# A change to a kernel

A Trainium2 kernel in raw Bass. Each change is traced through the code before it is run; then its result is given, and at the end why.

## The inputs

From the reference program:

~~~python
kernel_name = 'mk_gnn_preln_d1_gnn_r8_98e71b'
_drawn_inputs = setup_inputs
def setup_inputs(seed: int=0):
    np.random.seed(seed)
    _w = jnp.asarray
    def _rec_inputs():
        import jax
        import jax.numpy as jnp
        _gk = jax.random.key(seed)
        x = -0.0005121 + 1.001 * jax.random.normal(jax.random.fold_in(_gk, 1), (12500, 64), jnp.float32)
        _s = jax.random.randint(jax.random.fold_in(_gk, 2), (100000,), 0, 12500, jnp.int32)
        _d = jax.random.randint(jax.random.fold_in(_gk, 3), (100000,), 0, 12500, jnp.int32)
        _loop = jnp.arange(12500, dtype=jnp.int32)
        src = jnp.concatenate([_s, _d, _loop])
        dst = jnp.concatenate([_d, _s, _loop])
        _o = jnp.argsort(dst, stable=True)
        src = src[_o]
        dst = dst[_o]
        edge_weight1 = jax.random.uniform(jax.random.fold_in(_gk, 12), (212500, 1), jnp.float32, 0.0, 0.999999)
        return (x, src, dst, edge_weight1)
    x, src, dst, edge_weight1 = _rec_inputs()
    def _L0_gnn_setup():
        import jax, jax.numpy as jnp
        import numpy as np
        N_NODES = 6250
        N_EDGES = 100000
        NODE_NF = 64
        HIDDEN_NF = 128
        def _linear_params(key, fan_in, fan_out):
            kw, kb = jax.random.split(key)
            bound = 1.0 / np.sqrt(fan_in)
            W = jax.random.uniform(kw, (fan_in, fan_out), minval=-bound, maxval=bound, dtype=jnp.float32)
            b = jax.random.uniform(kb, (fan_out,), minval=-bound, maxval=bound, dtype=jnp.float32)
            return (W, b)
        key = jax.random.key(seed)
        ks = jax.random.split(key, 8)
        h = jax.random.normal(ks[0], (N_NODES, NODE_NF), dtype=jnp.float32)
        row = jax.random.randint(ks[1], (N_EDGES,), 0, N_NODES)
        col = jax.random.randint(ks[2], (N_EDGES,), 0, N_NODES)
        dist = jax.random.uniform(ks[3], (N_EDGES, 1), dtype=jnp.float32)
        eW1, eb1 = _linear_params(ks[4], 2 * NODE_NF + 1, HIDDEN_NF)
        eW2, eb2 = _linear_params(ks[5], HIDDEN_NF, HIDDEN_NF)
        nW1, nb1 = _linear_params(ks[6], HIDDEN_NF + NODE_NF, HIDDEN_NF)
        nW2, nb2 = _linear_params(ks[7], HIDDEN_NF, NODE_NF)
        return {'h': h, 'row': row, 'col': col, 'dist': dist, 'eW1': eW1, 'eb1': eb1, 'eW2': eW2, 'eb2': eb2, 'nW1': nW1, 'nb1': nb1, 'nW2': nW2, 'nb2': nb2}
    _L0_gnn_all = _L0_gnn_setup()
    _L0_gnn_in = {k: v for k, v in _L0_gnn_all.items() if k in ('eW1', 'eb1', 'eW2', 'eb2', 'nW1', 'nb1', 'nW2', 'nb2')}
    del _L0_gnn_all
    return {'x': x, 'src': src, 'dst': dst, 'edge_weight1': edge_weight1, 'L0_gnn_eW1': _L0_gnn_in['eW1'], 'L0_gnn_eb1': _L0_gnn_in['eb1'], 'L0_gnn_eW2': _L0_gnn_in['eW2'], 'L0_gnn_eb2': _L0_gnn_in['eb2'], 'L0_gnn_nW1': _L0_gnn_in['nW1'], 'L0_gnn_nb1': _L0_gnn_in['nb1'], 'L0_gnn_nW2': _L0_gnn_in['nW2'], 'L0_gnn_nb2': _L0_gnn_in['nb2']}
def setup_inputs(seed=0):
    import zlib
    import numpy as np
    out = dict(_drawn_inputs(seed))
    spreads = {}
    factors = {'edge_weight1': 43.543, 'L0_gnn_eb1': 2.706, 'L0_gnn_nb1': 4.602}
    for name, (base, spread) in spreads.items():
        noise = np.random.default_rng([zlib.crc32(name.encode()), seed]).standard_normal(out[name].shape)
        drawn = base * np.exp(spread * noise) if base else spread * noise
        out[name] = jnp.asarray(drawn.astype(out[name].dtype))
    for name, factor in factors.items():
        out[name] = (out[name] * factor).astype(out[name].dtype)
    return out
~~~

## The kernel

This version passes the check below. Parts that the changes do not touch are left out, as marked.

~~~python
import concourse.bass as bass
from concourse import mybir
from contextlib import ExitStack
N, NF, HF = 12500, 64, 128
E = 212500
P = 128
NB = (N + P - 1) // P
NPAD = NB * P
LAST = N - (NB - 1) * P
NBIN = NB + 1
C = 1664
LASTC = E - (P - 1) * C
GC = 4
SC = 32
# ... lines 15 to 20 left out
U = 4
# ... lines 22 to 31 left out
POSB = 13
# ... lines 33 to 42 left out
FINAL = (E // P + 3) // U
TAIL = (FINAL + 1) // 8 * 8
NF2 = NFC + 1
assert (NG - 1) * U < E // P + NB <= NT and FINAL + NFC == NG - 1
def ge(eng, sem, val):
    if not isinstance(val, int) or val > 0:
        eng.wait_ge(sem, val)
def gnn(nc, x, src, dst, ew, eW1, eb1, eW2, eb2, nW1, nb1, nW2, nb2, out):
    fp32, bf16, i32, fp16 = mybir.dt.float32, mybir.dt.bfloat16, mybir.dt.int32, mybir.dt.float16
    ALU, ACT, AX = mybir.AluOpType, mybir.ActivationFunctionType, mybir.AxisListType
    ds = bass.ds
# ... lines 54 to 58 left out
    with ExitStack() as ctx:
        def sb(name, shape, dt):
            return ctx.enter_context(nc.sbuf_tensor(name, shape, dt))
# ... lines 62 to 64 left out
        iob = sb("iob", [P, P], bf16)
        pidx = sb("pidx", [P, 1], fp32)
        identf = sb("identf", [P, P], fp32)
        identb = sb("identb", [P, P], bf16)
# ... lines 69 to 74 left out
        LD = LATE[:, 0:ND * P // 2].bitcast(bf16).rearrange("p (k a) -> p k a", a=P)
# ... lines 76 to 88 left out
        eb1c = sb("eb1c", [HF, 1], fp32)
        nb1c = sb("nb1c", [HF, 1], fp32)
        nW1a = sb("nW1a", [NF, HF], fp32)
# ... lines 92 to 94 left out
        P3all = sb("P3", [P, 3 * NPAD], bf16)
        P3 = [P3all[:, q * NPAD:(q + 1) * NPAD] for q in range(3)]
# ... lines 97 to 103 left out
        AO = [part(o1 + k * GC * P // 2, GC * P // 2).bitcast(fp16).rearrange("p (c a) -> p c a", a=P) for k in range(4)]
        o1 += 2 * GC * P
        BV = [part(o1 + k * 4 * PW, 4 * PW).bitcast(fp16).rearrange("p (c n) -> p c n", n=PW) for k in range(3)]
# ... lines 107 to 109 left out
        HOT = SC * NBIN
# ... lines 111 to 114 left out
        OHS = sb("OHS", [P, 2 * HOT], bf16)
        OH = [t.rearrange("p (u b r) -> p u b r", r=4, b=NBIN) for t in (OHA, OHS[:, :])]
        TWv = P3all[:, 0:2 * C].bitcast(fp32)
        TWI = P3all[:, 0:2 * C].bitcast(i32)
        BKN, LO = (P3all[:, a * C:(a + 1) * C] for a in (2, 3))
        NH = C // HC
# ... lines 121 to 124 left out
        HD = (NBIN + 15) // 16
# ... lines 126 to 131 left out
        CNT = scratch(HD, NH * 8).bitcast(fp16).rearrange("p (s l) -> p s l", l=16)
        SPREAD = scratch(HD, 8 * P).bitcast(fp16).rearrange("p (l b) -> p l b", b=P)
        PICK = scratch(4 * HD, 2 * HD).bitcast(fp16)[:, 0:4 * HD]
# ... lines 135 to 147 left out
        OB = [t[:, HD * QC:].rearrange("p (l c) -> p l c", c=QC) for t in PLN]
        assert o1 + 2 * (HD + 16) * QC <= 3 * NPAD
# ... lines 150 to 154 left out
        assert o1 <= VO and HF % (16 * NPL) == 0
        GA = sb("GA", [P, 4 * U * HF], fp32)
        used = [0]
        def ga(shape, dt):
            o, used[0] = used[0], used[0] + shape[1]
            assert used[0] <= 4 * U * HF
# ... lines 161 to 183 left out
        CB = 7
        NCH = NB // CB
# ... lines 186 to 189 left out
        st = sb("st", [P, 4, CB], fp32)
# ... lines 191 to 196 left out
        BG = 4
        RW = [sb(f"RW{k}", [P, BG * U, 4], fp32) for k in range(2)]
        LI = [sb(f"LI{k}", [P, BG * U], i32) for k in range(2)]
        EW = [sb(f"EW{k}", [P, BG * U], i32) for k in range(2)]
# ... lines 201 to 215 stand in the diff
        DCI = ED[:, CH:CH + CHB]
        IOT = ED[:, 3584:3584 + NG]
        o1 = CH + CHB
        def ed(cols):
            nonlocal o1
            o1 += cols
            assert o1 <= 3584
# ... lines 223 to 227 left out
        MM = ed(CH // 2 + 1).bitcast(bf16)
# ... lines 229 to 233 left out
        assert o1 <= 3072
        SELC = ED[:, CH // 2:CH // 2 + 4 * CW].bitcast(bf16).rearrange("p (c b) -> p c b", b=CW)
        assert CH // 2 + 4 * CW <= CH
        banks = [ctx.enter_context(nc.psum_tensor(f"bk{i}", [P, 512], fp32)) for i in range(8)]
        TRb = banks[4][:, 256:512].bitcast(bf16)
# ... lines 239 to 250 stand in the diff
        s_rec = [sem(f"s_rec{k}") for k in range(2)]
        s_g = [sem(f"s_g{k}") for k in range(4 * U)]
        s_fx = [sem(f"s_fx{k}") for k in range(4)]
        s_fy = [sem(f"s_fy{k}") for k in range(6)]
# ... lines 255 to 257 left out
        def blocks(g, engine):
            return nc.values_load_multi_w_load_instructions(
                BT[0:1, ds(g * U, U)], engines=[engine], min_val=0, max_val=(NB - 1) * P,
                skip_runtime_bounds_check_because="BT is clipped to them when it is made")[1]
# ... lines 262 to 270 left out
        when = {x: n for n, x in enumerate(x for x in map(step, range(NSLOT)) if x)}
# ... lines 272 to 277 left out
        def bits_at(t):
            if ended(t) is not None:
                return 2 * ended(t)
            if ended(t - 5) is not None:
                return 2 * ended(t - 5) + 1
            return None
        def flip_at(t):
            for d in (2, 3):
                if t % 2 == OFF % 2 and bits_at(t - d) is not None:
                    return bits_at(t - d)
            return None
        def tiles(g):
            return E // P + NB - (NG - 1) * U if isinstance(g, int) and g == NG - 1 else U
        def node_steps(parts):
            at = {}
            for q in range(NCH):
                t0 = 24 + 30 * q
                for name, off, f in parts:
                    if off is None:
# ... lines 297 to 316 left out
        def _(e):
# ... lines 318 to 324 left out
            for k in range(16):
                e.dma_start(init_d.rearrange("(a p r) w -> a p (r w)", a=16, p=P)[k], INI).then_inc(s["zero"], 16)
# ... lines 327 to 345 left out
            def side(q):
                e.wait_ge(s[f"scat{q % 4}"], 16 * CHB * (q // 4 + 1))
                e.wait_ge(s["acc"], 16 * max(1, q - 2))
                e.dma_start(SIDE[q % 4][0:NB, :], rec_d[SIDE0 + q % 4 * P:SIDE0 + q % 4 * P + NB, :])\
# ... lines 350 to 364 left out
            rg = rows_d.rearrange("(g u p) w -> p g u w", p=P, u=BG * U)
            def load_rec(i, k):
                ge(e, s["ix"], i * 2 + (k - 1))
                e.dma_start(RW[k][:, :, :], rg[:, ds(i * 2 + k, 1), :, :].rearrange("p a u w -> p (a u) w"))\
# ... lines 369 to 371 left out
            with e.Fori(1, TAIL // (2 * BG)) as i:
                for k in range(2):
                    load_rec(i, k)
            def load_u(c):
                ge(e, s["fd"], c - 3)
                w, rows = size(c)
                e.dma_start(UR[c % 4][:, 0:w], u_d[:, c * 512:c * 512 + w]).then_inc(s_fx[c % 4], 16)
# ... lines 379 to 383 left out
            def store(c):
                e.wait_ge(s["fo"], c + 1)
                w, rows = size(c)
                e.dma_start(nodes(out, c), XR[c % 6][0:rows, :]).then_inc(s_out[c % 6], 16)
            left = list(range(TAIL // BG, NG // BG))
            for b in left[:2]:
# ... lines 390 to 395 stand in the diff
            for b in left[2:5]:
                load_rec(b // 2, b % 2)
            for c in range(NF2):
# ... lines 399 to 409 left out
        def _(e):
            e.memset(SRC[:, LASTC:C], NB * P).then_inc(s["ms"], 1)
# ... lines 412 to 439 left out
            e.wait_ge(s["zero"], 16 * 16)
# ... lines 441 to 450 left out
            def clear():
                e.wait_ge(s["ai"], 1)
                e.indirect_dma_start(rec_d, bass.IndirectOffsetOnAxis(ap=AIX[0:NB, 0:1], axis=0),
                                     SIDE[0][0:NB, :], None).then_inc(s["acc"], 16)
            def join(q):
                e.wait_ge(s[f"sd{q % 4}"], 16 * (q // 4 + 1))
                e.wait_ge(s["acc"], 16 * (q + 1))
                e.indirect_dma_start(rec_d, bass.IndirectOffsetOnAxis(ap=AIX[0:NB, q:q + 1], axis=0),
                                     SIDE[q % 4][0:NB, :], None, compute_op=ALU.add).then_inc(s["acc"], 16)
# ... lines 460 to 466 left out
                        scatter(q, c)
            e.wait_ge(s_hq[0], 32 * (NCH // 2))
            e.wait_ge(s_hq[1], 32 * (NCH // 2) + 16)
# ... lines 470 to 477 stand in the diff
                                         bass.IndirectOffsetOnAxis(ap=IX[g // BG % 2][:, k * U + u:k * U + u + 1], axis=0))\
                     .then_inc(s_g[k % 4 * U + u], 16)
            e.wait_ge(s["ix"], 1)
# ... lines 481 to 483 left out
        def _(e):
            own = [0]
            def link(ins):
                own[0] += 1
                ins.then_inc(s_v, 1)
                e.wait_ge(s_v, own[0])
            def mark(ins):
                own[0] += 1
                ins.then_inc(s_v, 1)
# ... lines 493 to 496 left out
            link(e.tensor_scalar(identf[:, :], iof[:, :], pidx[:, :], None, ALU.is_equal))
            link(e.tensor_scalar(cl[:, 0:1], pidx[:, :], -4.0, None, ALU.add))
            link(e.tensor_scalar(PICK, iof[0:4 * HD, 0:4 * HD], cl[0:4 * HD, 0:1], None, ALU.is_equal))
            e.tensor_tensor(PICK, identf[0:4 * HD, 0:4 * HD], PICK, ALU.subtract).then_inc(s["pk"], 1)
            li = Lf.bitcast(i32)
            link(e.tensor_copy(li, iof[:, :]))
            link(e.tensor_scalar(li, li, 19, MARK << 16, ALU.logical_shift_left, ALU.bitwise_or))
            e.tensor_copy(iob[:, :], Lf)
            e.tensor_scalar(identb[:, :], iof[:, :], pidx[:, :], None, ALU.is_equal)
            e.tensor_scalar(negb[:, :], iof[:, :], pidx[:, :], -1.0, ALU.is_equal, ALU.mult)
            e.tensor_scalar(Um[:, :], iof[:, :], pidx[:, :], None, ALU.is_le)
            e.tensor_scalar(NMI[:, :], iof[:, :], pidx[:, :], -float(2 << 22), ALU.is_equal, ALU.mult)
            link(e.tensor_scalar(Ls[:, :], iof[:, :], pidx[:, :], None, ALU.is_gt))
            for k in range(ND):
                ins = e.scalar_tensor_tensor(out=LD[:, k, :], in0=identf[:, :], scalar=float(1 << (POSB + k)),
                                             in1=Ls[:, :], op0=ALU.mult, op1=ALU.add)
            ins.then_inc(s["cm"], 1)
            e.wait_ge(s["es"], 48)
            for q in range(NQC):
# ... lines 516 to 524 left out
                for b in range(16):
                    ins = e.tensor_scalar(OB[q % 2][:, b, :], LO[:, cs], float(b), None, ALU.is_equal)
                ins.then_inc(s["o1"], 1)
            link(e.tensor_scalar(cl[:, 7:8], pidx[:, :], -16.0, None, ALU.mult))
            link(e.tensor_scalar(BOFF, iof[0:HD, :], cl[0:HD, 7:8], None, ALU.add))
            link(e.tensor_tensor(SPREAD, BOFF.rearrange("p (l b) -> p l b", l=1).broadcast_to([HD, 16, P]),
                                 iof[0:HD, 0:16].rearrange("p (l b) -> p l b", b=1).broadcast_to([HD, 16, P]),
                                 ALU.is_equal))
# ... lines 533 to 546 left out
            def onehot(b):
# ... lines 548 to 550 left out
                e.tensor_tensor(OH[i % 2][:, u:u + 2, :, :], iota_b, bk, ALU.is_equal).then_inc(s["o2"], 1)
# ... lines 552 to 687 left out
            def indexed(q):
                e.wait_ge(s["up"], q + 1)
                e.scalar_tensor_tensor(out=IDX[q % 4][:, :], in0=dsum[:, :], scalar=1.0, in1=DCI,
                                       op0=ALU.mult, op1=ALU.add).then_inc(s["dr"], 1)
            def tile_blocks(k, half):
                if half == 0:
                    if k:
                        link(e.tensor_scalar(cl[:, 6:7], cl[:, 6:7], -float(NG), None, ALU.add))
                    e.tensor_scalar(MT[0:NB, 0:NG], IOT[0:NB, :],
                                    cl[0:NB, 6:7], None, ALU.is_ge).then_inc(s["m"], 1)
# ... lines 698 to 715 left out
            def norm2(q, _):
                e.wait_ge(s["rt"], q + 1)
# ... lines 718 to 720 left out
            e.wait_ge(s["zero"], 16 * 16)
            for t in range(NR + OFF + 4):
# ... lines 723 to 727 left out
                elif t == 2:
                    addresses()
                elif t == 4:
                    differences()
                elif 6 <= t <= 18 and t % 2 == 0:
# ... lines 733 to 735 left out
                if bits_at(t) is not None:
# ... lines 737 to 751 left out
            for q in range(3):
                e.tensor_scalar(msk[:, q:q + 1], pidx[:, :], float(q), None, ALU.is_equal)
# ... lines 754 to 759 left out
            link(e.tensor_tensor(b2s[:, 0, :], b2s[:, 0, :], b2s[:, 1, :], ALU.add))
            link(e.tensor_tensor(b2s[:, 0, :], b2s[:, 0, :], b2s[:, 2, :], ALU.add))
            link(e.tensor_copy(B2[:, :, :], b2s[:, 0:1, :].broadcast_to([P, U, HF])))
# ... lines 763 to 765 left out
            e.memset(AGG[:, 0:16 * CW], 0.0).then_inc(s["ad"], 1)
            def decode(j, k, n, used=None):
                raw = RW[k].bitcast(i32)
                e.wait_ge(s_rec[k], n * 16 + 16)
                if used is not None:
                    e.wait_ge(s["oh"], used)
                    e.wait_ge(s["st"], used)
# ... lines 773 to 778 left out
                e.tensor_scalar(IX[k][:, :], raw[:, :, 1], 13, MARK - 1, ALU.logical_shift_right, ALU.bitwise_and)
                e.wait_ge(s["dk"], j * 2 + 2)
                e.scalar_tensor_tensor(out=EW[k][:, :], in0=raw[:, :, 0], scalar=13, in1=LOWS[k][:, :],
                                       op0=ALU.logical_shift_left, op1=ALU.bitwise_or).then_inc(s["ix"], 1)
# ... lines 783 to 794 stand in the diff
                for u in range(tiles(i * 8 + k)):
                    w = k % BG * U + u
                    e.wait_ge(s_g[k % 4 * U + u], i * 32 + (k // 4 * 16 + 16))
                    ins = e.scalar_tensor_tensor(out=G[k % 4 * U + u], in0=c_bc[:, :], scalar=ew[:, w:w + 1],
# ... lines 799 to 805 stand in the diff
                    e.tensor_tensor(AGG[:, ds(v, P)], banks[6 + k % 2][:, u * P:(u + 1) * P],
                                    AGG[:, ds(v, P)], ALU.add).then_inc(s["ad"], 1)
            decode(0, 0, 0)
            decode(1, 1, 0)
# ... lines 810 to 827 stand in the diff
                e.wait_ge(s_fy[c % 6], 16 * (c // 6 + 1))
                e.tensor_tensor(t, t, nb2_bc[0:rows, :].rearrange("p (a f) -> p a f", a=1).broadcast_to([rows, 4, NF]),
                                ALU.add).then_inc(s["fb"], 1)
            def hidden(c):
                w, rows = size(c)
                e.wait_ge(s["fz"], c + 1)
                e.wait_ge(s_fx[c % 4], 16 * (c // 4 + 1))
                u = UR[c % 4][:, 0:w]
                e.tensor_tensor(u, banks[1 + c % 2 * 2][:, 0:w], u, ALU.add).then_inc(s["fa"], 1)
            def finish(c):
                w, rows = size(c)
                t = XR[c % 6][0:rows, :]
                e.wait_ge(s["fu"], c + 1)
                e.wait_ge(s["fb"], c + 1)
                e.tensor_tensor(t, banks[5][0:rows, 0:4 * NF], t, ALU.add).then_inc(s["fo"], 1)
            for g in range(TAIL, FINAL + NF2 + 6):
# ... lines 844 to 850 left out
                if g - 2 < NG:
                    add(g - 2, (g - 2) % 4)
                if g % BG == BG - 1 and g // BG + 2 < NG // BG:
                    decode(g // BG + 2, g // BG % 2, g // (2 * BG) + 1, g + 1)
                if 0 <= c - 5 < NF2:
                    bias(c - 5)
# ... lines 857 to 859 left out
        def _(e):
# ... lines 861 to 867 left out
            def tally(h):
# ... lines 869 to 873 left out
                for m in range(4):
                    c = HC * h - q * QC + m * 4
                    last = e.matmul(banks[ring[f % 6]][0:4 * HD, h % 8 * 64:h % 8 * 64 + 64],
# ... lines 877 to 879 left out
                if h % 8 == 7:
                    last.then_inc(s["f1"], 1)
                elif h % (NH // NQC) == NH // NQC - 1:
                    last.then_inc(s["oq"], 1)
            def pick(f):
# ... lines 885 to 887 left out
                for j in range(4):
                    last = e.matmul(banks[4 - f % 2 * 2][0:HD, 0:P], PICK.rearrange("p (h j) -> p j h", j=4)[:, j, :], v[:, :, j],
                                    start=(j == 0), stop=(j == 3))
                last.then_inc(s["rr"], 1)
# ... lines 892 to 899 left out
            for l in range(16):
                last = e.matmul(banks[2][:, 0:NH], SPREAD[:, l, :], CNT[:, :, l], start=(l == 0), stop=(l == 15))
            last.then_inc(s["hc"], 1)
            e.wait_ge(s["x8"], 1)
            for k in range(2):
                last = e.transpose(XTb[:, k * P:(k + 1) * P], X8[:, k, :, :].rearrange("p c j -> p (c j)"), identb[:, :])
            last.then_inc(s["xt"], 1)
# ... lines 907 to 909 left out
            def ladder(i, u):
                z = banks[i % 2][:, 0:4 * NBIN]
                oh = OH[i % 2].rearrange("p u b r -> p u (b r)")
# ... lines 913 to 925 left out
            def place(v):
# ... lines 927 to 931 left out
                for k in range(GC):
                    last = e.matmul(PZ[q % 2], AO[v % 4][:, k, :], BV[v // 2 % 3][:, v % 2 * GC + k, :],
                                    start=(v % 8 == 0 and k == 0), stop=(v % 8 == 7 and k == GC - 1))
                last.then_inc(s["so"], 1)
            flipped, matched = [], [0]
            def flipbits(c):
# ... lines 938 to 941 left out
                for k in range(4):
                    last = e.transpose(TRb[:, k * P:(k + 1) * P],
                                       T16b[c % 2][:, 8 * k:8 * k + 8, :].rearrange("p c j -> p (c j)"), identb[:, :])
                last.then_inc(s["tr"], 1)
# ... lines 946 to 959 left out
            def chunks(q):
                e.wait_ge(s["mm"], q + 1)
                ge(e, s["up"], q - 1)
                for m in range(CHB):
                    z = DZ[q % 2][:, 3 * m:3 * m + 3]
                    e.matmul(z, MM[0:NBIN, 2 + m * P:2 + (m + 1) * P], dd3[0:NBIN, q, :], start=True, stop=False)
                    last = e.matmul(z, MM[0:NBIN, 1 + m * P:1 + (m + 1) * P], ee3[0:NBIN, q, :],
                                    start=False, stop=True)
                last.then_inc(s["dd"], 1)
            def flip(q, hb):
# ... lines 970 to 976 left out
                for b in range(4 * hb, min(CB, 4 * hb + 4)):
                    last = e.matmul(banks[5][0:NF, (b - 4 * hb) * P:(b - 4 * hb + 1) * P],
                                    H[q % 2][:, b, :], identf[:, :], start=True, stop=True)
                last.then_inc(s["t1"] if hb else s["hd"], 1)
# ... lines 981 to 987 left out
            def less1(q, b):
                B = q * CB + b
                e.wait_ge(s["qc"], B + 1)
                e.matmul(banks[5 + B % 2][:, 0:HF], negb[:, :], P3[0][:, HF * B:HF * (B + 1)], start=False, stop=True,
                         skip_group_check=True).then_inc(s["r1"], 1)
            def less2(q, b):
                B = q * CB + b
                e.wait_ge(s["p2c"], B + 1)
                e.matmul(banks[5 + B % 2][:, 0:HF], negb[:, :], P3[1][:, HF * B:HF * (B + 1)], start=False, stop=True,
                         skip_group_check=True).then_inc(s["r2"], 1)
            node = node_steps(((0, 6, lambda q, _: flip(q, 0)), (0, 9, lambda q, _: flip(q, 1)), (0, None, pq), (2, None, less1), (4, None, less2)))
            for t in range(NR + OFF + 4):
# ... lines 1000 to 1012 left out
                if flip_at(t) is not None:
# ... lines 1014 to 1027 left out
                if NSLOT < t <= NSLOT + 12 and (t - NSLOT - 1) % 3 == 0:
                    k = (t - NSLOT - 1) // 3
                    e.wait_ge(s["m"], k + 1)
                    e.matmul(banks[0][0:1, 0:NG], ones[0:NB, 0:1],
                             MT[0:NB, 0:NG],
# ... lines 1033 to 1100 stand in the diff
                ge(e, s["fa"], c - 1)
                e.matmul(banks[1 + c % 2 * 2][:, 0:w], nW1b[:, :], AGG[:, c * 512:c * 512 + w], start=True, stop=True)\
                 .then_inc(s["fz"], 1)
            def outer(c):
                w, rows = size(c)
                e.wait_ge(s["fd"], c + 1)
                ge(e, s["fo"], c)
                hid = F1[c % 3][:, 0:w].rearrange("p (n j) -> p j n", j=4)
                for j in range(4):
# ... lines 1110 to 1128 stand in the diff
        def _(e):
            e.wait_ge(s["ms"], 3)
            e.wait_ge(s["es"], 48)
            ewf = ew.rearrange("n a -> (n a)")
# ... lines 1133 to 1135 left out
            def sums(f):
                e.wait_ge(s["f1"], f + 1)
                ge(e, s["rr"], f - 1)
                e.activation(SUMS[f % 2], banks[(0, 1, 3, 5, 6, 7)[f % 6]][0:4 * HD, :], ACT.Copy).then_inc(s["sm"], 1)
            def cnt(f):
                e.wait_ge(s["rr"], f + 1)
                e.activation(CNT[:, 8 * f:8 * f + 8, :].rearrange("p s l -> p (s l)"), banks[4 - f % 2 * 2][0:HD, 0:P],
                             ACT.Copy).then_inc(s["cs"], 1)
            def base(i):
                e.wait_ge(s["dq"], 1)
                ge(e, s["bi"], i)
                for r in range(4):
                    e.activation(DG[:, :].rearrange("p (b r) -> p b r", r=4)[:, :, r], identf[:, 0:NBIN], ACT.Copy,
                                 scale=lbR[:, 4 * i + r:4 * i + r + 1]).then_inc(s["lbb"], 1)
            def select():
                e.wait_ge(s["xt"], 1)
                for c in range(8):
                    e.activation(SELR[:, c // GC, c % GC, :], XTb[:, 0:P], ACT.Copy, scale=DLT[:, c:c + 1]).then_inc(s["sl"], 1)
                    e.activation(SELC[:, c, :], XTb[:, P:P + CW], ACT.Copy, scale=DLT[:, c:c + 1]).then_inc(s["sl"], 1)
            def bitcopy(c):
                e.wait_ge(s["tr"], c + 1)
                ge(e, s["da"], 8 * (c - 1))
                e.activation(BTt[c % 2], TRb, ACT.Copy).then_inc(s["tc"], 1)
# ... lines 1159 to 1166 left out
            def paired(j):
                e.wait_ge(s["vp"], j + 1)
                w = (SRC, DST, T32, TWI)[j].bitcast(fp16).rearrange("p (c k) -> p c k", k=2)[:, :, 0:1]
                e.activation(VALP[0][:, :, j, :], w[:, 0:CV, :].broadcast_to([P, CV, 2]), ACT.Copy)
                e.activation(VALP[1][:, :, j, :], w[:, CV:C, :].broadcast_to([P, C - CV, 2]), ACT.Copy).then_inc(s["vw"], 1)
            def root(q, _):
                e.wait_ge(s["xm"], q + 1)
                ge(e, s["rcp"], q)
                for b in range(CB):
                    e.activation(SQ[:, b, :], XM[:, b, :], ACT.Square, accum_out=st[:, 2, b:b + 1]).then_inc(s["var"], 1)
                e.wait_ge(s["var"], CB * (q + 1))
                e.activation(st[:, 3, :], st[:, 2, :], ACT.Sqrt, scale=1.0 / NF, bias=epsc[:, :]).then_inc(s["rt"], 1)
            def scaled(q, _):
                e.wait_ge(s["rcp"], q + 1)
                ge(e, s["t1"], q - 1)
                for b in range(CB):
                    e.activation(H[q % 2][:, b, :], XM[:, b, :], ACT.Relu, scale=st[:, 3, b:b + 1]).then_inc(s["h"], 1)
            def tohT(q, hb):
                if hb == 0 and q >= 2:
                    e.wait_ge(s_hq[q % 2], 32 * (q // 2))
                e.wait_ge(s["t1"] if hb else s["hd"], q + 1)
# ... lines 1188 to 1190 left out
                e.activation(HT[q % 2][:, hb * 512:hb * 512 + n], banks[5][0:NF, 0:n], ACT.Copy).then_inc(s["ht"], 1)
            def split1(q, b):
# ... lines 1193 to 1196 left out
                e.activation(P3[0][:, o:o + HF], z[:, 0:HF], ACT.Copy)
                e.activation(QS[q % 2][:, b, :], z[:, HF:2 * HF], ACT.Copy).then_inc(s["qc"], 1)
            def split2(q, b):
# ... lines 1200 to 1202 left out
                e.activation(P3[1][:, o:o + HF], banks[5 + B % 2][:, 0:HF], ACT.Copy).then_inc(s["p2c"], 1)
            def split3(q, b):
# ... lines 1205 to 1208 left out
                e.activation(P3[2][:, o:o + HF], banks[5 + B % 2][:, 0:HF], ACT.Copy).then_inc(s["p3"], 1)
# ... lines 1210 to 1219 left out
            for t in range(NR + OFF + 4):
# ... lines 1221 to 1223 left out
                if flip_at(t) is not None:
                    bitcopy(flip_at(t))
                if 12 <= t <= 20 and t % 2 == 0 and t != 18:
                    paired({12: 0, 14: 1, 16: 2, 20: 3}[t])
                if v % 2 == 1 and 0 <= v + 3 < NR:
                    colhot((v + 3) // 2)
                if 0 <= v < NR:
# ... lines 1231 to 1259 stand in the diff
            e.wait_ge(s["w"], 16 * 11)
# ... lines 1261 to 1282 stand in the diff
                w, rows = size(c)
                e.wait_ge(s["fa"], c + 1)
                ge(e, s["fu"], c - 2)
                e.activation(F1[c % 3][:, 0:w], UR[c % 4][:, 0:w], ACT.Silu, bias=nb1c[:, :]).then_inc(s["fd"], 1)
# ... lines 1287 to 1297 stand in the diff
        "L0_gnn_nW1", "L0_gnn_nb1", "L0_gnn_nW2", "L0_gnn_nb2"]
def kernel(**inputs):
    import numpy as _np
    import concourse.bacc as _bacc
# ... lines 1302 to 1312 left out
~~~

## The check

Each version is built for the chip and then run in the instruction-level simulator with its race detector on. The run must end, and the outputs must be finite and agree with the reference within bounds. A version can fail by a data race, a semaphore race, a deadlock, NaN or inf, wrong values, a read of memory that it has not written, or a refusal by the build. The simulator fills memory that was never written with NaN and refuses most reads of bytes that still belong to an earlier tile.

## Change 1, to the kernel above

~~~diff
--- before.py
+++ after.py
@@ -201,15 +201,17 @@
         IX = [sb(f"IX{k}", [P, BG * U], i32) for k in range(2)]
         LOWS = [sb(f"LOWS{k}", [P, BG * U], i32) for k in range(2)]
         G = [GA[:, k * HF:(k + 1) * HF] for k in range(4 * U)]
-        OHb = [OHS[:, k * 512:(k + 1) * 512].rearrange("p (u a) -> p u a", a=P) for k in range(4)]
-        OHT = [OHS[:, 2048 + k * 512:2048 + (k + 1) * 512] for k in range(2)]
+        OHb = [OHS[:, k * 512:(k + 1) * 512].rearrange("p (u a) -> p u a", a=P) for k in range(8)]
+        OHT = [OHS[:, 4096 + k * 512:4096 + (k + 1) * 512] for k in range(2)]
         ED = sb("ED", [P, 8 * 512], fp32)
         OHf = [ED[:, k * 512:(k + 1) * 512].rearrange("p (u a) -> p u a", a=P) for k in range(4)]
         E1 = [ED[:, (4 + k) * 512:(5 + k) * 512] for k in range(2)]
         E2 = [ED[:, (6 + k) * 512:(7 + k) * 512] for k in range(2)]
-        UR = [OHS[:, 3072 + k * 1024:3072 + (k + 1) * 1024].bitcast(fp32) for k in range(3)] + [sb("UR", [P, 512], fp32)]
+        UR = [sb("UR", [P, 512], fp32)] + [OHS[:, o:o + 1024].bitcast(fp32) for o in (5120, 2048, 3072)]
+        assert 5120 + 1024 <= 2 * HOT
         F1 = [QSall[:, HF + k * 512:HF + (k + 1) * 512] for k in range(3)]
         XR = [t[:, 0:4, :].rearrange("p a f -> p (a f)") for t in (XC[0], XC[1], XM, SQ, H[0], H[1])]
+        assert TAIL % 8 == 0
         IOJ = ED[:, 0:CH // 2].bitcast(fp16)
         IR = (NT + 15) // 16
         INI = ED[:, 3072:3072 + IR * 4]
@@ -239,12 +241,12 @@
         PZ = [banks[2 + k][:, 0:PW] for k in range(2)]
         DZ = [banks[2 + k][:, PW:PW + 3 * CHB] for k in range(2)]
         XTb = banks[6][:, 256:512].bitcast(bf16)
-        TPb = banks[0][:, :].bitcast(bf16)[:, 0:512]
+        TPb = [banks[k][:, :].bitcast(bf16)[:, 0:512] for k in range(2)]
         HU = HT[0][:, 0:P]
         US = QS[0][:, 0, :]
         names = ("hl um uc us fa es sp bt pk oq sm cs rr hc fb cst io w ms ed edc o1 f1 cc lb tl tb df dq m mb o2 p2 tt lbb bi cm vw cb tr tc dc da co vp xs x8 xt sl bv a1 so mm dd dr up rec ai sd0 sd1 sd2 sd3 acc ix "
                  "xm sq h t1 ht pq p1 r1 r2 p2c p3 rcp ep dk qc fin htd qd ini scat0 scat1 scat2 scat3 "
-                 "oh st ad tp z1 z2 ap oT of e1 e2 zero var rt hd fz fu fo fd outs one").split()
+                 "ps as oh st ad tp z1 z2 ap oT of e1 e2 zero var rt hd fz fu fo fd outs one").split()
         s = {n: sem("s_" + n) for n in names}
         s_x = [sem(f"s_x{j}") for j in range(2)]
         s_hq = [sem(f"s_hq{j}") for j in range(2)]
@@ -390,6 +392,8 @@
                 load_rec(b // 2, b % 2)
             e.wait_ge(s["us"], 16 * NB)
             for c in range(4):
+                if c == 2:
+                    e.wait_ge(s["as"], TAIL + 3)
                 load_u(c)
             for c in range(5):
                 load_nodes(c)
@@ -470,8 +474,10 @@
             def gather(g):
                 k = g % 4
                 for u in range(tiles(g)):
-                    if u == 0:
-                        ge(e, s["z1"], g - 3)
+                    if u == 0 and g >= TAIL + 4:
+                        e.wait_ge(s["z1"], g - 3 - TAIL)
+                    elif u == 0 and (g >= TAIL or g % 2 == 0):
+                        ge(e, s["ps"], g - 1 if g >= TAIL else g if g >= 4 else 0)
                     if u == 2 and g + 1 < NG and (g + 1) % BG == 0:
                         e.wait_ge(s["ix"], (g + 1) // BG + 1)
                     e.indirect_dma_start(G[k % 4 * U + u], None, q_d,
@@ -783,12 +789,17 @@
             def build(g, k, j=None):
                 if j is not None:
                     e.wait_ge(s["ix"], j + 1)
-                ge(e, s["tp"], g - 3)
-                ge(e, s["of"], g - 3)
+                if isinstance(g, int) and g >= TAIL + 4:
+                    e.wait_ge(s["tp"], g - 3 - TAIL)
+                    e.wait_ge(s["of"], g - 3 - TAIL)
+                    ohb = OHb[k % 4]
+                else:
+                    ge(e, s["as"], g - 3)
+                    ohb = OHb[k % 8]
                 li = LI[k // BG][:, :].bitcast(fp32)
                 for u in range(tiles(g)):
                     w = k % BG * U + u
-                    ins = e.tensor_scalar(OHb[k % 4][:, u, :], iob[:, :], li[:, w:w + 1], None, ALU.is_equal)
+                    ins = e.tensor_scalar(ohb[:, u, :], iob[:, :], li[:, w:w + 1], None, ALU.is_equal)
                 ins.then_inc(s["oh"], 1)
             def weigh(i, k):
                 ew = EW[k // BG][:, :].bitcast(fp32)
@@ -799,7 +810,12 @@
                                                  in1=G[k % 4 * U + u], op0=ALU.mult, op1=ALU.add)
                 ins.then_inc(s["st"], 1)
             def add(g, k):
-                e.wait_ge(s["ap"], g + 1)
+                if isinstance(g, int) and g >= TAIL - 2:
+                    e.wait_ge(s["ap"], g + 3 - TAIL)
+                elif isinstance(g, int):
+                    e.wait_ge(s["ps"], min(g + 7, TAIL + 3))
+                else:
+                    e.wait_ge(s["ps"], g + 7)
                 vs = blocks(g, mybir.EngineType.DVE)
                 for u, v in enumerate(vs[0:tiles(g)]):
                     e.wait_ge(s["ad"], g * U + (u + 1))
@@ -810,18 +826,20 @@
             build(0, 0, 0)
             for k in range(8):
                 build(k + 1, (k + 1) % 8, (k + 1) // BG if (k + 1) % BG == 0 else None)
+                if k == 7:
+                    add(0, 0)
                 weigh(0, k)
-                if k >= 2:
-                    add(k - 2, k % 4)
                 if k % BG == BG - 1:
                     decode(2 + k // BG, k // BG, 1, k + 1)
             with e.Fori(1, TAIL // 8) as i:
                 for k in range(8):
                     build(i * 8 + (k + 1), (k + 1) % 8, i * 2 + (k + 1) // BG if (k + 1) % BG == 0 else None)
+                    add(i * 8 + (k - 7), (k + 1) % 4)
                     weigh(i, k)
-                    add(i * 8 + (k - 2), k % 4)
                     if k % BG == BG - 1:
                         decode(i * 2 + (2 + k // BG), k // BG, i + 1, i * 8 + (k + 1))
+            for g in range(TAIL - 7, TAIL - 2):
+                add(g, g % 4)
             def bias(c):
                 w, rows = size(c)
                 t = XR[c % 6][0:rows, :].rearrange("p (j f) -> p j f", f=NF)
@@ -1033,68 +1051,88 @@
                              start=True, stop=True).then_inc(s["mb"], 1)
                 for f, q, b in node.get(t, ()):
                     f(q, b)
-            def mA(g, k):
-                e.wait_ge(s["oh"], g + 1)
-                ge(e, s["oT"], g)
-                for u in range(tiles(g)):
-                    last = e.transpose(TPb[:, u * P:(u + 1) * P], OHb[k][:, u, :], identb[:, :])
-                last.then_inc(s["tp"], 1)
-            def mB(g, k):
-                vs = blocks(g, mybir.EngineType.PE)
-                e.wait_ge(s["oT"], g + 1)
-                e.wait_ge(s["st"], g + 1)
-                ge(e, s["e1"], g)
-                for u, v in enumerate(vs[0:tiles(g)]):
-                    z = banks[2][:, u * P:(u + 1) * P]
-                    e.matmul(z, G[k * U + u], identf[:, :], is_transpose=True, start=True, stop=False)
+            def transposed(z, k, n=U):
+                for u in range(n):
+                    last = e.transpose(z[:, u * P:(u + 1) * P], OHb[k][:, u, :], identb[:, :])
+                return last
+            def first(z, g, k, n=U):
+                for u, v in enumerate(blocks(g, mybir.EngineType.PE)[0:n]):
+                    zu = z[:, u * P:(u + 1) * P]
+                    e.matmul(zu, G[k % 4 * U + u], identf[:, :], is_transpose=True, start=True, stop=False)
                     for q in range(3):
-                        last = e.matmul(z, P3[q][:, ds(v, HF)], OHT[k % 2][:, u * P:(u + 1) * P],
+                        last = e.matmul(zu, P3[q][:, ds(v, HF)], OHT[k % 2][:, u * P:(u + 1) * P],
                                         start=False, stop=(q == 2))
-                last.then_inc(s["z1"], 1)
-            def mC(g, k):
-                e.wait_ge(s["e1"], g + 1)
-                ge(e, s["e2"], g)
-                n = tiles(g)
-                z = banks[4]
+                return last
+            def second(z, k, n=U):
                 e.matmul(z[:, 0:n * HF], ones[:, :], B2[:, 0:n, :].rearrange("p a b -> p (a b)"), start=True, stop=False)
                 for u in range(n):
                     last = e.matmul(z[:, u * HF:(u + 1) * HF], E1[k % 2][:, u * P:(u + 1) * P], W2[:, :],
                                     start=False, stop=(u == n - 1))
-                last.then_inc(s["z2"], 1)
-            def mD(g, k):
-                e.wait_ge(s["e2"], g + 1)
-                e.wait_ge(s["of"], g + 1)
-                ge(e, s["ad"], (g - 1) * U + 1)
-                for u in range(tiles(g)):
+                return last
+            def summed(k, n=U):
+                for u in range(n):
                     last = e.matmul(banks[6 + k % 2][:, u * P:(u + 1) * P], E2[k % 2][:, u * HF:(u + 1) * HF],
-                                    OHf[k][:, u, :], start=True, stop=True)
-                last.then_inc(s["ap"], 1)
+                                    OHf[k % 4][:, u, :], start=True, stop=True)
+                return last
+            def mA(g):
+                e.wait_ge(s["oh"], g + 1)
+                ge(e, s["oT"], g - TAIL)
+                transposed(TPb[0], g % 4, tiles(g)).then_inc(s["tp"], 1)
+            def mB(g):
+                e.wait_ge(s["oT"], g + 1 - TAIL)
+                e.wait_ge(s["st"], g + 1)
+                ge(e, s["e1"], g - TAIL)
+                first(banks[2], g, g, tiles(g)).then_inc(s["z1"], 1)
+            def mC(g):
+                ge(e, s["e1"], g + 1 - TAIL)
+                ge(e, s["e2"], g + 1 - TAIL)
+                second(banks[4], g, tiles(g)).then_inc(s["z2"], 1)
+            def mD(g):
+                ge(e, s["e2"], g + 2 - TAIL)
+                ge(e, s["of"], g + 1 - TAIL)
+                e.wait_ge(s["ad"], (g - 1) * U + 1)
+                summed(g, tiles(g)).then_inc(s["ap"], 1)
             e.wait_ge(s["p3"], NB)
             e.wait_ge(s["qc"], NB)
             e.wait_ge(s["bt"], 4)
             def node_part(i):
                 e.wait_ge(s["hl"], i * 16 + 16)
-                ge(e, s["uc"], i)
-                e.matmul(banks[1][:, 0:P], nW1a[:, :], HU, start=True, stop=True).then_inc(s["um"], 1)
-            for k in range(4):
-                mA(k, k)
-                if k >= 2:
-                    mD(k - 2, k - 2)
-                if k >= 1:
-                    mC(k - 1, k - 1)
-                mB(k, k)
-                if k == 0:
-                    node_part(0)
-            for lo, hi in ((1, NB), (NB, TAIL // 4)):
+                e.matmul(banks[0][:, 256:256 + P], nW1a[:, :], HU, start=True, stop=True)
+            def step_of_loop(g, k, h=None, first_steps=False):
+                e.wait_ge(s["oh"], g + 1)
+                ge(e, s["as"], g - 1)
+                if h is not None:
+                    node_part(h)
+                last = transposed(TPb[k % 2], k % 8)
+                if not first_steps or g >= 2:
+                    e.wait_ge(s["st"], g - 1)
+                    last = first(banks[2 + k % 2], g + (-2), k + 6)
+                if not first_steps or g >= 4:
+                    last = second(banks[4 + k % 2], k + 4)
+                if not first_steps or g >= 6:
+                    ge(e, s["ad"], (g - 7) * U + 1 if not first_steps else 0)
+                    last = summed(k + 2)
+                last.then_inc(s["ps"], 1)
+            for g in range(8):
+                step_of_loop(g, g, g // 4 if g % 4 == 0 else None, True)
+            for lo, hi in ((1, NB // 2), (NB // 2, TAIL // 8)):
                 with e.Fori(lo, hi) as i:
-                    for k in range(4):
-                        g = i * 4 + k
-                        mA(g, k)
-                        mD(i * 4 + (k - 2), (k - 2) % 4)
-                        mC(i * 4 + (k - 1), (k - 1) % 4)
-                        mB(g, k)
-                        if k == 0 and hi == NB:
-                            node_part(i)
+                    for k in range(8):
+                        step_of_loop(i * 8 + k, k, i * 2 + k // 4 if hi == NB // 2 and k % 4 == 0 else None)
+            for g in (TAIL, TAIL + 1):
+                e.wait_ge(s["as"], g - 1)
+                e.wait_ge(s["st"], g - 1)
+                first(banks[2 + g % 2], g - 2, g - 2)
+                second(banks[4 + g % 2], g - 4)
+                e.wait_ge(s["ad"], (g - 7) * U + 1)
+                summed(g - 6).then_inc(s["ps"], 1)
+            e.wait_ge(s["as"], TAIL + 1)
+            second(banks[4], TAIL - 2)
+            e.wait_ge(s["ad"], (TAIL - 5) * U + 1)
+            summed(TAIL - 4)
+            e.wait_ge(s["as"], TAIL + 2)
+            e.wait_ge(s["ad"], (TAIL - 4) * U + 1)
+            summed(TAIL - 3).then_inc(s["ps"], 1)
             def inner(c):
                 w, rows = size(c)
                 e.wait_ge(s["ad"], (FINAL + c) * U + tiles(FINAL + c) + 1)
@@ -1110,19 +1148,20 @@
                     last = e.matmul(banks[5][0:rows, j * NF:(j + 1) * NF], hid[:, j, :],
                                     nW2s[:, :], start=True, stop=True)
                 last.then_inc(s["fu"], 1)
-            e.wait_ge(s["uc"], NB)
             for g in range(TAIL, FINAL + NF2 + 5):
                 c = g - FINAL
                 if g < NG:
-                    mA(g, g % 4)
+                    mA(g)
+                if g == TAIL:
+                    e.wait_ge(s["as"], TAIL + 3)
                 if g - 2 < NG:
-                    mD(g - 2, (g - 2) % 4)
+                    mD(g - 2)
                 if 0 <= c - 3 < NF2:
                     inner(c - 3)
                 if g - 1 < NG:
-                    mC(g - 1, (g - 1) % 4)
+                    mC(g - 1)
                 if g < NG:
-                    mB(g, g % 4)
+                    mB(g)
                 if 0 <= c - 5 < NF2:
                     outer(c - 5)
         @block.scalar
@@ -1231,29 +1270,19 @@
                     rowhot(v)
                 for f, q, b in node.get(t, ()):
                     f(q, b)
-            def tcopy(g, k):
-                e.wait_ge(s["tp"], g + 1)
-                ge(e, s["z1"], g - 1)
-                n = tiles(g) * P
-                e.activation(OHT[k % 2][:, 0:n], TPb[:, 0:n], ACT.Copy).then_inc(s["oT"], 1)
-                ge(e, s["ap"], g - 3)
-                e.activation(OHf[k][:, 0:tiles(g), :], OHb[k][:, 0:tiles(g), :], ACT.Copy).then_inc(s["of"], 1)
-            def silu1(g, k):
-                e.wait_ge(s["z1"], g + 1)
-                ge(e, s["z2"], g - 1)
-                n = tiles(g) * P
-                e.activation(E1[k % 2][:, 0:n], banks[2][:, 0:n], ACT.Silu, bias=eb1c[:, :]).then_inc(s["e1"], 1)
-            def silu2(g, k):
-                e.wait_ge(s["z2"], g + 1)
-                ge(e, s["ap"], g - 1)
-                n = tiles(g) * HF
-                e.activation(E2[k % 2][:, 0:n], banks[4][:, 0:n], ACT.Silu).then_inc(s["e2"], 1)
+            def copied(z, k, n=U):
+                return e.activation(OHT[k % 2][:, 0:n * P], z[:, 0:n * P], ACT.Copy)
+            def widened(ohb, k, n=U):
+                return e.activation(OHf[k % 4][:, 0:n, :], ohb[:, 0:n, :], ACT.Copy)
+            def silu1(z, k, n=U):
+                return e.activation(E1[k % 2][:, 0:n * P], z[:, 0:n * P], ACT.Silu, bias=eb1c[:, :])
+            def silu2(z, k, n=U):
+                return e.activation(E2[k % 2][:, 0:n * HF], z[:, 0:n * HF], ACT.Silu)
             def load_h(i):
                 e.dma_start(HU, hT_d[:, ds(i * P, P)]).then_inc(s["hl"], 16)
             def node_part(i):
-                e.wait_ge(s["um"], i + 1)
                 ge(e, s["us"], i * 16)
-                e.activation(US, banks[1][:, 0:P], ACT.Copy).then_inc(s["uc"], 1)
+                e.activation(US, banks[0][:, 256:256 + P], ACT.Copy).then_inc(s["uc"], 1)
                 e.wait_ge(s["uc"], i + 1)
                 e.dma_start(u_d[:, ds(i * P, P)], US).then_inc(s["us"], 16)
                 load_h(i + 1)
@@ -1261,22 +1290,32 @@
             e.wait_ge(s_hq[0], 32 * (NCH // 2))
             e.wait_ge(s_hq[1], 32 * (NCH // 2) + 16)
             load_h(0)
-            for k in range(4):
-                tcopy(k, k)
-                if k:
-                    silu2(k - 1, k - 1)
-                silu1(k, k)
-                if k == 0:
-                    node_part(0)
-            for lo, hi in ((1, NB), (NB, TAIL // 4)):
+            def step_of_loop(g, k, h=None, first_steps=False):
+                e.wait_ge(s["ps"], g + 1)
+                last = copied(TPb[k % 2], k)
+                if h is not None:
+                    node_part(h)
+                if not first_steps or g >= 2:
+                    last = silu1(banks[2 + k % 2], k)
+                if not first_steps or g >= 4:
+                    silu2(banks[4 + k % 2], k)
+                    last = widened(OHb[(k + 4) % 8], k)
+                last.then_inc(s["as"], 1)
+            for g in range(8):
+                step_of_loop(g, g, g // 4 if g % 4 == 0 else None, True)
+            for lo, hi in ((1, NB // 2), (NB // 2, TAIL // 8)):
                 with e.Fori(lo, hi) as i:
-                    for k in range(4):
-                        g = i * 4 + k
-                        tcopy(g, k)
-                        silu2(i * 4 + (k - 1), (k - 1) % 4)
-                        silu1(g, k)
-                        if k == 0 and hi == NB:
-                            node_part(i)
+                    for k in range(8):
+                        step_of_loop(i * 8 + k, k, i * 2 + k // 4 if hi == NB // 2 and k % 4 == 0 else None)
+            for g in (TAIL, TAIL + 1):
+                e.wait_ge(s["ps"], g + 1)
+                silu1(banks[2 + g % 2], g)
+                silu2(banks[4 + g % 2], g)
+                widened(OHb[(g + 4) % 8], g).then_inc(s["as"], 1)
+            e.wait_ge(s["ps"], TAIL + 3)
+            silu2(banks[4], TAIL)
+            widened(OHb[6], TAIL + 2)
+            widened(OHb[7], TAIL + 3).then_inc(s["as"], 1)
             e.wait_ge(s["hl"], 16 * (NB + 1))
             e.wait_ge(s["us"], 16 * NB)
             def silu3(c):
@@ -1287,11 +1326,19 @@
             for g in range(TAIL, FINAL + NF2 + 4):
                 c = g - FINAL
                 if g < NG:
-                    tcopy(g, g % 4)
+                    e.wait_ge(s["tp"], g + 1 - TAIL)
+                    ge(e, s["z1"], g - 1 - TAIL)
+                    copied(TPb[0], g, tiles(g)).then_inc(s["oT"], 1)
+                    ge(e, s["ap"], g - 1 - TAIL)
+                    widened(OHb[g % 4], g, tiles(g)).then_inc(s["of"], 1)
                 if g - 1 < NG:
-                    silu2(g - 1, (g - 1) % 4)
+                    e.wait_ge(s["z2"], g + 1 - TAIL)
+                    ge(e, s["ap"], g - TAIL)
+                    silu2(banks[4], g - 1, tiles(g - 1)).then_inc(s["e2"], 1)
                 if g < NG:
-                    silu1(g, g % 4)
+                    e.wait_ge(s["z1"], g + 1 - TAIL)
+                    ge(e, s["z2"], g - TAIL)
+                    silu1(banks[2], g, tiles(g)).then_inc(s["e1"], 1)
                 if 0 <= c - 4 < NF2:
                     silu3(c - 4)
 _INS = ["x", "src", "dst", "edge_weight1", "L0_gnn_eW1", "L0_gnn_eb1", "L0_gnn_eW2", "L0_gnn_eb2",
~~~

### Trace

1. Hunks, in order.
   - OHb goes to 8 slots (OHS 0..4095) and OHT moves to 4096..5119. UR becomes its own tensor plus OHS at 5120, 2048 and 3072.
   - TPb becomes two halves, in banks 0 and 1. Semaphores `ps` and `as` are added.
   - The sync queue waits on `as` before `load_u(2)`.
   - The gather waits on `ps`, and later on a rebased `z1`.
   - `build` and `add` get new waits, and `add` lags by 7.
   - PE and ACT loops become one step per group, over banks 0/1, 2/3, 4/5 and 6/7. `node_part` moves to bank 0 columns 256..383. Drain steps are added.
   - Tail counters are rebased by TAIL.

2. Constants. E//P = 1660, NB = 98, FINAL = 1663//4 = 415 and TAIL = 416, so the new assert holds. NG = 440. HOT = 32*99 = 3168, so OHS has 6336 columns and 5120+1024 = 6144 fits. SBUF does not grow.

3. Pipeline in step s. PE transposes block s, runs `first` on s-2, `second` on s-4 and `summed` on s-6. ACT copies s, runs silu1 on s-2, silu2 and `widened` on s-4. PE waits `as` >= s-1, so ACT step s-2 is done. OHT(s-2), E1(s-4), E2(s-6) and OHf(s-6) all come from ACT step s-2 or earlier. ACT waits `ps` >= s+1, so the PE reads of the old OHT, E1 and E2 in step s are finished before ACT overwrites them. Indices at k=1: `summed(3)` takes OHf[3], and block s-6 = 8i-5 is 3 mod 4. They agree.

4. Are the PSUM pairs safe? TPb[k%2], banks 2/3 and banks 4/5 are rewritten two steps later, behind `as` >= s-1. Banks 6/7 wait `ad` >= (s-7)*4+1, which is `add(s-8)` complete, the same parity. In steps 6 and 7 there is no earlier sum. Step 8 asks for 5, which is `add(0)`, issued at k == 7.

5. OHb slot. `build(g)` waits `as` >= g-3, so ACT step g-4 is done, and it widened block g-8. At g=419 that is `as` >= 416, block 411. From g=420, slot 0 was block 416, and `tp` >= 1 and `of` >= 1 cover its two readers.

6. G slots. `gather(g)` needs `first` of block g-4, which is PE step g-2. Even g waits `ps` >= g, which also covers g+1. g=5 needs step 3, and gather(4) waited for `ps` >= 4. g=419 waits 418, which is drain step 417, holding block 415. g=420 waits `z1` >= 1, block 416. No slot is overwritten early.

7. Could the loops deadlock? Before `weigh(g)`, DVE runs `build(g+1)` (needs `as` >= g-2) and `add(g-7)` (needs `ps` >= g, step g-1). Step g-1 needs `st` >= g-2, `oh` >= g, `as` >= g-2 and `add(g-9)`. The `st`, `oh` and `add(g-9)` needs are earlier on DVE, and `as` >= g-2 is ACT step g-3, which needs `ps` >= g-2, an earlier PE step. `gather(g)` needs at most step g-1. The chain moves.

8. Drain. Steps 416 and 417 sum 410 and 411 and give `ps` 417 and 418. Then 412 and 413 are summed behind `ad` for 410 and 411, giving 419. The DVE loop ends at add(408), then 409..413 wait 416, 417, 418, 419, 419. The `as` total is 416+2+1 = 419 = TAIL+3, the value PE and `load_u(2)` use. Records 106 onward are loaded after that wait. Reaching 419 needs blocks up to 415 and decodes up to 105, whose loads come in `left[:2]`. No cycle appears.

9. Tail counts. `ap` starts at block 414 with 1, and `add` asks g+3-TAIL. `z2` starts at block 415, and silu2 of g-1 asks g+1-TAIL. OHf reuse asks `ap` >= g-1-TAIL, exactly block g-4. E1 reuse asks `z2` >= g-TAIL, block g-2. `mC(415)` reads E1[1] from ACT step 417, covered by `as` 419. The rebasing is consistent.

10. UR. UR[2] and UR[3] lie on OHb[4..7], whose last reader is `widened(OHb[7])`, carrying the final `as`. UR[1] at 5120 touches no live slot. The sharing closes on `e.wait_ge(s["as"], TAIL + 3)`.

11. Node part. PE writes banks[0] columns 256..383, while TPb[0] is fp32 columns 0..255 of that bank, so the bytes are disjoint. `h` comes only at k=0 and 4, giving 0,1 then 2..97. HU is reloaded after `uc`, which follows the matmul through `ps`. In steps with silu2, `last` is `widened`, issued after the US copy. ScalarE is strict FIFO by the Trainium skill's PSUM page, so `as` covers the US read.

12. Is step 0 covered the same way? There `last = copied(TPb[k % 2], k)`, then `node_part(h)` issues `e.activation(US, banks[0][:, 256:256 + P], ACT.Copy)`. With g=0 neither silu branch runs, so `last.then_inc(s["as"], 1)` lands on the copy issued before the US read. PE step 2 waits `oh` >= 3 and `as` >= 1, then transposes into bank 0. No printed wait ties that transpose to the US read. The bytes differ, and columns 256..383 are rewritten only at step 4, behind `as` >= 3, whose step-2 silu1 follows the US copy. So the exposure is the bank, not the data. The Trainium skill's PSUM page calls two engines on one bank × quadrant at once a collision even at disjoint columns.

13. Can the two meet in time? `oh` >= 3 is `build(2)`, issued after `weigh(0, 0)`, which waits four indirect gathers. US follows the copy immediately, after `hl`. Both `load_h(0)` and the gathers are issued after the same `s_hq` waits. One plain load of about 2 µs against four SWDGE gathers puts the US read well ahead, though nothing enforces it. A conflict judged by simultaneous access stays clean; one judged by ordering alone would be reported.

14. Operand legality. The bf16 transposes write a bf16 view, as before; `first` and `second` keep their start flags, one group per bank at a time. Banks 1, 3 and 5 were used earlier, and PE enters after `p3`, `qc` and `bt`. Lines 844-850 and the gather loop's header are left out; the slot argument in tail builds is taken to be g%8, as LI[k//BG] requires.

15. Weighing. All byte-level hazards, counts and cycles close. The riskiest access is the step-2 transpose in bank 0 beside the US read, which only timing separates; other bank-0 steps close on `ge(e, s["as"], g - 1)`. The forecast is a pass, with a PSUM bank conflict in the first steps as the main alternative.

Verdict before the run: it passes the check (chance of passing: 66 in 100).

### Result

The version failed with a data race.

~~~text
PsumBankConflict: PSUM bank conflict (core 0): PE WRITE(bk0) and the earlier Activation READ(bk0) both use PSUM bank 0, partitions 0-31, and nothing orders them: the earlier instruction is Activation instruction #1466 and engine PE is only synchronized with Activation instructions through #1465.
Prior Instruction I-30082 : ACT Activation out=[dt.float32@QS_set:[[1792, 128], [1, 128]]] in=[dt.float32@bk0_set+256:[[512, 128], [1, 128]], 0, 1, 0] func=ActivationFunctionType.Copy  update:S[s_uc]++1
Current Instruction I-21036 :  PE Matmult wait:S[s_as]>=1 out=[dt.bfloat16@bk0_set:[[1024, 128], [1, 128]]] in=[dt.bfloat16@identb_set:[[128, 128], [1, 128]], dt.bfloat16@OHS_set+1024:[[6336, 128], [1, 128]]] start_tensor_calc=True stop_tensor_calc=True is_transpose=True tile_size=(128, 128) tile_position=(0, 0) 
~~~

## Trying a fix

Step 12 found it: #1466 (I-30082) is block 0's US read of bk0, and `as` >= 1 on I-21036 reaches only #1465, the copy. PE needs the read's own `uc` before step 2; other node steps signal on a later activation.

~~~diff
--- before.py
+++ after.py
@@ -1102,4 +1102,6 @@
                 e.wait_ge(s["oh"], g + 1)
                 ge(e, s["as"], g - 1)
+                if first_steps and g == 2:
+                    e.wait_ge(s["uc"], 1)
                 if h is not None:
                     node_part(h)
~~~

The increment of `uc` is carried by the US activation itself, so waiting for 1 orders that bank-0 read before step 2's transpose. ACT needs only `ps` >= 1 and `hl` to get there, so no cycle arises. The second `uc` increment follows `ps` >= 5, hence this wait. Bank reuse, the drain and the rebased tail counts close on recount. The remaining risk is a later fault hidden by this early stop, perhaps in left-out lines. Chance of passing: 82 in 100.

The patched version passed the check.

The run confirms that ordering PE step 2 after the first US read clears the check, with no second fault; the patched version was not run on a chip. The patch cures the fault with one added wait, in step 2 alone. "ACT needs only `ps` >= 1 and `hl`" is inexact: PE waits on `hl`, and ACT also passes `e.wait_ge(s["w"], 16 * 11)` and two `s_hq` waits. No other printed place needs mending.

## Why change 1 failed

The deciding rule comes from the message: two engines on one PSUM bank and the same partitions need an order, even at disjoint columns. Before the change the node product had `banks[1]` to itself, away from `TPb` in bank 0, and PE waited `ge(e, s["uc"], i)` before rewriting it.

The Trainium skill's PSUM page says that such an overlap raises `PSUM_COLLISION` and spoils reads, so a chip would be harmed if the two meet in time.

The trace in hindsight. Step 12 reached the exact pair and said that no printed wait ties it. Steps 13 and 15 then let timing stand in for order, although step 13 itself had written "though nothing enforces it".

The timing argument was also incomplete. `gather` for groups 0 to 3 waits on no `ps`, and `build(2, ...)` on no `as`, so `oh` can reach 3 while PE step 0 still sits at `e.wait_ge(s["hl"], i * 16 + 16)`. If `hl` is late, `as` = 1 releases PE step 2 just as the US read starts.

Step 4 called the PSUM pairs safe by the count on `as`. That count covers the copy out of `TPb[0]` but not bank 0's other reader in step 0. Step 11 had the right test, which activation `last` names, and applied it to the steps with silu2.

To carry over. When a step's semaphore is attached to a variable such as `last`, check in each shortened first step which instruction really carries the increment and whether another PSUM access is issued after it. Two accesses by different engines to one bank and the same partitions that only timing separates are unordered, whatever the columns.
